# A change to a kernel

A Trainium2 kernel in raw Bass. Each change is traced through the code before it is run; then its result is given, and at the end why.

## The inputs

From the reference program:

~~~python
kernel_name = 'mk_sandwich_d1_jaxref_r4_12094c'
_drawn_inputs = setup_inputs
def setup_inputs(seed: int=0):
    np.random.seed(seed)
    _w = jnp.asarray
    def _L0_attn_setup():
        import jax, jax.numpy as jnp
        import numpy as np
        N_HEAD = 16
        HEAD_SIZE = 256
        EMBED = 256
        MULTI_HEAD_SIZE = HEAD_SIZE // N_HEAD
        B, S = (4, 512)
        key = jax.random.key(seed)
        k1, k2, k3, k4 = jax.random.split(key, 4)
        x = jax.random.normal(k1, (B, S, EMBED), dtype=jnp.float32)
        w_qkv = jax.random.normal(k2, (3 * HEAD_SIZE, EMBED), dtype=jnp.float32) * 0.02
        w_proj = jax.random.normal(k3, (EMBED, HEAD_SIZE), dtype=jnp.float32) * 0.02
        b_proj = jax.random.normal(k4, (EMBED,), dtype=jnp.float32) * 0.02
        return {'x': x, 'w_qkv': w_qkv, 'w_proj': w_proj, 'b_proj': b_proj}
    _L0_attn_in = _L0_attn_setup()
    def _L0_ffn_setup():
        import jax, jax.numpy as jnp
        import numpy as np
        E = 16
        F_C = 2.0
        D = 256
        I = 4 * D
        IS = 2 * D
        B, S = (4, 256)
        key = jax.random.key(seed)
        ks = jax.random.split(key, 8)
        w = 0.02
        return {'hidden_states': jax.random.normal(ks[0], (B, S, D), dtype=jnp.float32), 'gate_w': jax.random.normal(ks[1], (E, D), dtype=jnp.float32) * w, 'Wg': jax.random.normal(ks[2], (E, I, D), dtype=jnp.float32) * w, 'Wu': jax.random.normal(ks[3], (E, I, D), dtype=jnp.float32) * w, 'Wd': jax.random.normal(ks[4], (E, D, I), dtype=jnp.float32) * w, 'Sg': jax.random.normal(ks[5], (IS, D), dtype=jnp.float32) * w, 'Su': jax.random.normal(ks[6], (IS, D), dtype=jnp.float32) * w, 'Sd': jax.random.normal(ks[7], (D, IS), dtype=jnp.float32) * w}
    _L0_ffn_in = _L0_ffn_setup()
    _d = {'L0_attn_x': _L0_attn_in['x'], 'L0_attn_w_qkv': _L0_attn_in['w_qkv'], 'L0_attn_w_proj': _L0_attn_in['w_proj'], 'L0_attn_b_proj': _L0_attn_in['b_proj'], 'L0_ffn_gate_w': _L0_ffn_in['gate_w'], 'L0_ffn_Wg': _L0_ffn_in['Wg'], 'L0_ffn_Wu': _L0_ffn_in['Wu'], 'L0_ffn_Wd': _L0_ffn_in['Wd'], 'L0_ffn_Sg': _L0_ffn_in['Sg'], 'L0_ffn_Su': _L0_ffn_in['Su'], 'L0_ffn_Sd': _L0_ffn_in['Sd']}
    _x0 = _d['L0_attn_x']
    _d['L0_attn_x'] = jax.random.normal(jax.random.fold_in(jax.random.key(seed), 1), (8, 1024, 256), dtype=_x0.dtype)
    del _x0
    return _d
def setup_inputs(seed=0):
    import zlib
    import numpy as np
    out = dict(_drawn_inputs(seed))
    spreads = {}
    factors = {}
    for name, (base, spread) in spreads.items():
        noise = np.random.default_rng([zlib.crc32(name.encode()), seed]).standard_normal(out[name].shape)
        drawn = base * np.exp(spread * noise) if base else spread * noise
        out[name] = jnp.asarray(drawn.astype(out[name].dtype))
    for name, factor in factors.items():
        out[name] = (out[name] * factor).astype(out[name].dtype)
    return out
~~~

## The kernel

This version passes the check below. Parts that the changes do not touch are left out, as marked.

~~~python
import numpy as np
from contextlib import ExitStack
import concourse.bass as bass
from concourse import mybir
F32 = mybir.dt.float32
F32R = mybir.dt.float32r
BF16 = mybir.dt.bfloat16
I32 = mybir.dt.int32
ALU = mybir.AluOpType
ACT = mybir.ActivationFunctionType
AX = mybir.AxisListType
NB, S, D = 8, 1024, 256
T = NB * S
P = 128
E = 16
CAP = 2 * T // E
I_EXP, I_SH = 4 * D, 2 * D
KD = D // P
# ... lines 19 to 24 left out
def wait(eng, sem, value):
    if isinstance(value, int) and value <= 0:
        return
    eng.wait_ge(sem, value)
def mm3(pe, out, w_hi, w_lo, x_hi, x_lo, first, last):
    pe.matmul(out, w_hi, x_hi, start=first, stop=False)
    pe.matmul(out, w_hi, x_lo, start=False, stop=False)
    return pe.matmul(out, w_lo, x_hi, start=False, stop=last)
def layernorm_scale(v, part, mv, ve, y, shift, t, n):
    if part == 0:
        v.tensor_scalar(ve, mv[:, 0:n, 1], EPS, None, ALU.add)
        v.drain()
        v.tensor_scalar(y.bitcast(I32), ve.bitcast(I32), -0.5, 1597463007.0, ALU.mult, ALU.add)
        v.drain()
    for _ in range(1 + part):
        v.tensor_tensor(t, y, y, ALU.mult)
        v.drain()
        v.scalar_tensor_tensor(t, t, -0.5, ve, ALU.mult, ALU.mult)
        v.drain()
        last = v.scalar_tensor_tensor(y, t, 1.5, y, ALU.add, ALU.mult)
        v.drain()
    if part == 1:
        last = v.scalar_tensor_tensor(shift, mv[:, 0:n, 0], -1.0, y, ALU.mult, ALU.mult)
# ... lines 48 to 50 left out
def setup(nc, io, c):
    with ExitStack() as ctx:
# ... lines 53 to 55 left out
        ps = ctx.enter_context(nc.psum_tensor("ps_m", [P, KD, 512], F32))
        sem = lambda n: ctx.enter_context(nc.semaphore(n))
# ... lines 58 to 68 left out
        def _(g):
            g.memset(c.ident[:, :], 0.0)
            g.drain()
# ... lines 72 to 74 left out
        def _(pe):
            pe.wait_ge(s_ld["wq"], 16)
            pe.wait_ge(s_ld["wk"], 16)
            for m in range(KD):
                for k in range(KD):
                    i = pe.matmul(ps[:, m, 0:D], raw["wq"][:, k, m * P:(m + 1) * P], raw["wk"][:, k, :],
# ... lines 81 to 83 left out
        def _(a):
            a.wait_ge(s_m, 1)
            a.activation(mf[:, :, :], ps[:, :, 0:D], ACT.Copy, scale=0.25).then_inc(s_mf, 1)
        @blk.vector
        def _(v):
            for n, dst in (("wv", c.wv), ("wp", c.wp), ("m", c.m)):
# ... lines 90 to 96 left out
                v.drain()
                v.tensor_tensor(dst[1][:, :, :], src[:, :, :], dst[0][:, :, :].bitcast(F32), ALU.subtract)
def attention(nc, io, c):
    with ExitStack() as ctx:
# ... lines 101 to 125 left out
        sem = lambda n: ctx.enter_context(nc.semaphore(n))
# ... lines 127 to 368 left out
        def stats(v, src, n, part):
# ... lines 370 to 373 left out
            if part == 2:
                v.drain()
                for t in range(NT):
                    v.bn_aggr(mv[n][:, t, :], st[n][:, t, :])
                v.drain()
            return layernorm_scale(v, part - 2, mv[n], ve[:, :], rs[n][:, :], shift[n][:, :], tmp[:, :], NT)
        @blk.vector
        def _(v):
# ... lines 382 to 385 left out
            def body(R):
# ... lines 387 to 412 left out
                def gate_shift():
# ... lines 414 to 416 left out
                    v.drain()
                    v.tensor_tensor(SM[:, :, :], lg, gmax[:, :].unsqueeze(2).to_broadcast([P, NT, E]),
                                    ALU.subtract).then_inc(s_sm, 1)
                def gate_scores():
                    wait(v, s_sme, r - 1)
                    v.tensor_reduce(gsum[:, :], SM[:, :, :], AX.X, ALU.add)
                    v.drain()
                    v.reciprocal(gsum[:, :], gsum[:, :])
                    v.drain()
                    v.tensor_tensor(XNB[:, :, D:ROW], SM[:, :, :], gsum[:, :].unsqueeze(2).to_broadcast([P, NT, E]), ALU.mult)
                    v.drain()
                    v.tensor_copy(c.SC[:, :, bass.ds(2 * (r - 2), 2), :].rearrange("p j h e -> p h j e"),
# ... lines 429 to 435 left out
                def ln_y(part):
                    if part == 0:
                        v.drain()
# ... lines 439 to 459 left out
                for step in range(NT + 3 if R.attn else 0):
                    i0, i1, i3 = step, step - 1, step - 3
                    if i3 >= 0:
                        wait(v, s_oh, 8 * r + i3 + 1)
                        v.scalar_tensor_tensor(O[1][:, i3, :], psO[:, 0:D], rinv[:, i3:i3 + 1], O[0][:, i3, :].bitcast(F32),
                                               ALU.mult, ALU.subtract).then_inc(s_ol, 1)
# ... lines 466 to 475 left out
                            wait(v, s_pth, 2 * (8 * r + i1) + h + 1)
                            v.tensor_tensor(PT[1][:, i1 % 2, 4 * h:4 * h + 4, :],
                                            psPT[:, h * 512:(h + 1) * 512].rearrange("p (t c) -> p t c", t=4),
                                            PT[0][:, i1 % 2, 4 * h:4 * h + 4, :].bitcast(F32), ALU.subtract).then_inc(s_ptl, 1)
                    task(step, 1)
                    if step == 1 and R.gate:
                        gate_scores()
                if not R.attn:
                    if R.gate:
                        gate_scores()
                    if R.post:
                        for part in range(4):
                            ln_y(part)
                        for part in range(4):
                            ln_x1(part)
            rounds(v, body)
        @blk.gpsimd
        def _(g):
            def add_x(r):
                for h in range(2):
                    wait(g, s_yn, 2 * (r - 1) + h + 1)
                    x = X[:, (r - 1) % XS, 4 * h:4 * h + 4, :]
                    g.tensor_tensor(x, x, Y[:, 4 * h:4 * h + 4, :], ALU.add).then_inc(s_x1, 1)
            def body(R):
                r = R.r
                if R.post:
                    add_x(r)
            rounds(g, body)
SL = 32
NG = NU * E
SC_N = 4 * NG
CW = SC_N // GROUPS // 2
NBIT = 30
# ... lines 509 to 515 stand in the diff
        self.junk = sb("junk", [P, SC_N], BF16)
        self.cnt = sb("cnt", [P, 1])
        self.off, self.cand, self.BT = sb("off", [P, 1], I32), sb("cand", [P, 1], I32), sb("BT", [P, NBIT + 4], I32)
        self.same = sb("same", [P, P])
        self.mcol, self.mrow = sb("mcol", [P, P], I32), sb("mrow", [P, 1], I32)
        self.mcolf, self.mrowf = sb("mcolf", [P, P]), sb("mrowf", [P, 1])
        self.ones, self.incl, self.strict, self.identb = (sb(n, [P, P], BF16) for n in ("ones", "incl", "strict", "identb"))
        self.MT = sb("MT", [P, 2, SC_N], BF16)
        self.MK = sb("MK", [P, 4, 2, NG], BF16)
        self.RK = sb("RK", [P, 4, 2, NG])
        self.tot = [sb(f"tot{n}", [P, 2, NU, E]) for n in range(2)]
        self.PRE = sb("PRE", [P, 2, NG])
        self.digit = sb("digit", [P, SC_N], I32)
        self.LO, self.HI = (sb(n, [P, GROUPS, SC_N // GROUPS], BF16) for n in ("LO", "HI"))
        self.TV, self.TVi = sb("TV", [P, SC_N // GROUPS], BF16), sb("TVi", [P, SC_N // GROUPS], I32)
        self.pcol_i, self.pcol = sb("pcol_i", [P, 1], I32), sb("pcol", [P, 1])
        self.VI = sb("VI", [P, SL, CW], BF16)
        self.lo1 = sb("lo1", [P, 2, CW // GE, SL, GE], BF16)
        self.hi1 = sb("hi1", [P, SL, CW], BF16)
        self.val = sb("val", [P, 2, 2, SL, CW], BF16)
        self.vi, self.vu, self.vj = (sb(n, [P, 2, GE * SL], I32) for n in ("vi", "vu", "vj"))
        self.LS = sb("LS", [P, GROUPS, GE, SL], I32)
        self.s_const, self.s_sct, self.s_scv = sem("s_const"), sem("s_sct"), sem("s_scv")
        self.s_cnt, self.s_sum = sem("s_cnt"), sem("s_sum")
        self.s_mask, self.s_mt, self.s_mk = sem("s_mask"), sem("s_mt"), sem("s_mk")
        self.s_tot, self.s_totc, self.s_rank, self.s_rkc = sem("s_tot"), sem("s_totc"), sem("s_rank"), sem("s_rkc")
        self.s_dig, self.s_digc = sem("s_dig"), sem("s_digc")
        self.s_lo1, self.s_hi1 = sem("s_lo1"), sem("s_hi1")
        self.s_vp, self.s_vta, self.s_vtb = sem("s_vp"), sem("s_vta"), sem("s_vtb")
# ... lines 545 to 570 stand in the diff
                for f in table[s]:
                    f(eng)
    def pool(self, g):
        g.iota(self.mcol[:, :], [[1, P]], base=0, channel_multiplier=0)
        g.iota(self.mrow[:, :], [[0, 1]], base=0, channel_multiplier=1)
        g.iota(self.pcol_i[:, :], [[0, 1]], base=0, channel_multiplier=1)
        g.iota(self.TVi[:, :], [[NU, 4], [1, NU], [0, GE]], base=0, channel_multiplier=0)
        g.memset(self.ones[:, :], 1.0)
        for i in range(NBIT + 4):
            g.memset(self.BT[:, i:i + 1], 1 << (NBIT - 1 - i) if i < NBIT else 0)
        for v in range(SL):
            g.memset(self.VI[:, v, :], float(v))
        g.drain().then_inc(self.s_const, 1)
        for k in range(2 * GROUPS):
            if k >= 2:
                g.wait_ge(self.s_mul, 2 * (k - 1))
            g.wait_ge(self.s_hi1, 2 * k + 2)
            g.tensor_tensor(self.val[:, k % 2, 1, SL // 2:SL, :], self.hi1[:, SL // 2:SL, :], self.tile_numbers(k, SL // 2),
                            ALU.mult).then_inc(self.s_vtb, 1)
    def cols(self, k):
        return k // 2, slice(k % 2 * CW, (k % 2 + 1) * CW)
    def tile_numbers(self, k, n):
        return self.TV[:, self.cols(k)[1]].unsqueeze(1).to_broadcast([P, n, CW])
    def count(self, v, i):
        v.tensor_scalar(self.junk[:, :], self.SCT[:, :], self.cand[:, 0:1].bitcast(F32), 0.0, ALU.is_ge, ALU.add,
                        accum_out=self.cnt[:, 0:1]).then_inc(self.s_cnt, 1)
    def sum(self, pe, i):
        wait(pe, self.s_cnt, i + 1)
# ... lines 599 to 611 stand in the diff
        if not isinstance(s, int):
# ... lines 613 to 631 stand in the diff
    def p_sct(self, pe):
        for h in range(2):
            for j in range(4):
                i = pe.transpose(self.ps[:, h, j * P:(j + 1) * P], self.c.SC[:, j, 8 * h:8 * h + 8, :].rearrange("p u e -> p (u e)"),
                                 self.c.ident[:, :])
        i.then_inc(self.s_sct, 1)
    def a_sct(self, a):
        a.wait_ge(self.s_sct, 1)
        a.activation(self.SCT[:, :], self.ps[:, :, :].rearrange("p h c -> p (h c)"), ACT.Copy).then_inc(self.s_scv, 1)
    def v_const(self, v):
        v.wait_ge(self.s_const, 1)
        v.tensor_copy(self.mcolf[:, :], self.mcol[:, :])
        v.tensor_copy(self.mrowf[:, :], self.mrow[:, :])
        v.tensor_copy(self.pcol[:, :], self.pcol_i[:, :])
        v.tensor_copy(self.TV[:, :], self.TVi[:, :])
        v.tensor_copy(self.identb[:, :], self.c.ident[:, :])
        v.tensor_copy(self.cand[:, :], self.BT[:, 0:1])
        v.drain()
        v.tensor_scalar(self.incl[:, :], self.mcolf[:, :], self.mrowf[:, 0:1], None, ALU.is_ge)
        v.tensor_scalar(self.strict[:, :], self.mcolf[:, :], self.mrowf[:, 0:1], None, ALU.is_gt)
        v.tensor_scalar(self.mcol[:, :], self.mcol[:, :], E - 1, None, ALU.bitwise_and)
        v.tensor_scalar(self.mrow[:, :], self.mrow[:, :], E - 1, None, ALU.bitwise_and)
        v.drain()
        v.tensor_copy(self.mcolf[:, :], self.mcol[:, :])
        v.tensor_copy(self.mrowf[:, :], self.mrow[:, :])
        v.drain()
        v.tensor_scalar(self.same[:, :], self.mcolf[:, :], self.mrowf[:, 0:1], None, ALU.is_equal)
        v.wait_ge(self.s_scv, 1)
        v.drain()
    def v_masks(self, v):
        thr = self.cand[:, 0:1].bitcast(F32)
        v.tensor_scalar(self.MT[:, 0, :], self.SCT[:, :], thr, None, ALU.is_gt)
        v.tensor_scalar(self.MT[:, 1, :], self.SCT[:, :], thr, None, ALU.is_equal).then_inc(self.s_mask, 1)
    def p_masks(self, pe):
        pe.wait_ge(self.s_mask, 1)
        for k in range(2):
            out = self.ps[:, k, :].bitcast(BF16)
# ... lines 669 to 671 left out
    def a_mk(self, a):
        a.wait_ge(self.s_mt, 1)
        for k in range(2):
            for h in range(2):
                i = a.activation(self.MK[:, :, k, h * P:(h + 1) * P],
                                 self.ps[:, k, :].bitcast(BF16)[:, h * 512:(h + 1) * 512].rearrange("p (j q) -> p j q", j=4), ACT.Copy)
# ... lines 678 to 680 left out
    def p_tot(self, pe):
        pe.wait_ge(self.s_mk, 1)
        for j in range(4):
            i = pe.matmul(self.ps[:, 0, :], self.ones[:, :], self.mk(j), start=(j == 0), stop=(j == 3))
        i.then_inc(self.s_tot, 1)
    def a_tot(self, a):
        a.wait_ge(self.s_tot, 1)
        a.activation(self.tot[0][:, :, :, :].rearrange("p k u e -> p (k u e)"), self.ps[:, 0, :], ACT.Copy).then_inc(self.s_totc, 1)
    def p_rank(self, pe, js):
        for j in js:
            pe.wait_ge(self.s_totc, 1)
            if j >= 1:
                wait(pe, self.s_rkc, j - 1)
            for jj in range(4):
                i = pe.matmul(self.ps[:, (j + 1) % 2, :], (self.incl if jj < j else self.strict)[:, :], self.mk(jj),
                              start=(jj == 0), stop=(jj == 3))
            i.then_inc(self.s_rank, 1)
    def a_rank(self, a, js):
        for j in js:
            a.wait_ge(self.s_rank, j + 1)
            a.activation(self.RK[:, j, :, :].rearrange("p k n -> p (k n)"), self.ps[:, (j + 1) % 2, :], ACT.Copy).then_inc(self.s_rkc, 1)
    def v_prefix(self, v):
        v.wait_ge(self.s_totc, 1)
        cur, step = 0, 1
        while step < NU:
# ... lines 706 to 708 left out
            v.drain()
            cur, step = 1 - cur, 2 * step
        self.inc = self.tot[cur]
    def v_ahead(self, v):
# ... lines 713 to 715 left out
        v.drain()
        v.tensor_tensor(pre[:, 1, :, :], pre[:, 1, :, :], inc[:, 0, NU - 1:NU, :].to_broadcast([P, NU, E]), ALU.add)
        v.drain()
    def v_rank(self, v):
# ... lines 720 to 722 left out
        v.drain()
    def v_slot(self, v):
        for k in range(2):
            v.scalar_tensor_tensor(self.RK[:, :, k, :], self.RK[:, :, k, :], -4096.0, self.MK[:, :, k, :], ALU.add, ALU.mult)
        v.drain()
    def v_slot2(self, v):
        v.tensor_tensor(self.RK[:, :, 0, :], self.RK[:, :, 0, :], self.RK[:, :, 1, :], ALU.add)
        v.drain()
        v.tensor_scalar(self.SCT[:, :].bitcast(I32).rearrange("p (j n) -> p j n", j=4), self.RK[:, :, 0, :], 4096.0, None, ALU.add)
        v.drain()
    def v_digits(self, v):
        slot = self.SCT[:, :].bitcast(I32)
        v.tensor_scalar(self.digit[:, :], slot, 5, None, ALU.logical_shift_right)
        v.drain()
        v.tensor_scalar(slot, slot, SL - 1, None, ALU.bitwise_and).then_inc(self.s_dig, 1)
    def a_digits(self, a):
# ... lines 739 to 763 left out
    def v_valt(self, v, k):
        v.wait_ge(self.s_hi1, 2 * k + 2)
        v.tensor_tensor(self.val[:, k % 2, 1, 0:SL // 2, :], self.hi1[:, 0:SL // 2, :], self.tile_numbers(k, SL // 2),
                        ALU.mult).then_inc(self.s_vta, 1)
    def a_valp(self, a, k, h):
        a.wait_ge(self.s_hi1, 2 * k + h + 1)
        if h == 0:
            wait(a, self.s_mul, 2 * (k - 1))
        n = slice(h * SL // 2, (h + 1) * SL // 2)
        a.activation(self.val[:, k % 2, 0, n, :], self.hi1[:, n, :], ACT.Copy, scale=self.pcol[:, 0:1]).then_inc(self.s_vp, 1)
    def p_lists(self, pe, k, h):
        g = k // 2
        if h == 0:
            pe.wait_ge(self.s_lo1, 2 * k + 2)
            pe.wait_ge(self.s_vp, 2 * k + 2)
            pe.wait_ge(self.s_vta, k + 1)
            pe.wait_ge(self.s_vtb, k + 1)
            if k % 2 == 0:
                wait(pe, self.s_dec, g - 1)
        tiles = CW // GE
        for t in range(h * tiles // 2, (h + 1) * tiles // 2):
            cols = slice(t * GE, (t + 1) * GE)
            i = pe.matmul(self.ps[:, g % 2, 0:2 * SL * GE], self.lo1[:, k % 2, t, :, :].rearrange("p v e -> p (v e)"), self.val[:, k % 2, :, :, cols],
                          start=(k % 2 == 0 and t == 0), stop=(k % 2 == 1 and t == tiles - 1))
        i.then_inc(self.s_mul, 1)
    def a_dec(self, a, g):
        a.wait_ge(self.s_mul, 4 * (g + 1))
        wait(a, self.s_ls, g)
        a.activation(self.vi[:, :, :].rearrange("m a (e h) -> m a h e", e=GE),
                     self.ps[:, g % 2, 0:2 * SL * GE].rearrange("m (a h e) -> m a h e", a=2, e=GE), ACT.Copy).then_inc(self.s_dec, 1)
    def v_dec(self, v, g):
        v.wait_ge(self.s_dec, g + 1)
        u, j = self.vu[:, 0, :], self.vj[:, 0, :]
        v.tensor_scalar(u, self.vi[:, 1, :], NU - 1, None, ALU.bitwise_and)
        v.tensor_scalar(j, self.vi[:, 1, :], 4, None, ALU.logical_shift_right)
        v.drain()
        v.scalar_tensor_tensor(j, self.vi[:, 0, :], 4.0, j, ALU.mult, ALU.add)
# ... lines 801 to 807 stand in the diff
                         self.LS[e:e + GE * (SL - 1) + 1:GE, :, e, :]).then_inc(self.s_lst, 16)
        sp.wait_ge(self.s_lst, 16 * GE)
        sp.dma_start(self.c.IDX[:, :, :], self.io["LIST"].rearrange("e (p c) -> p e c", p=P)).then_inc(self.s_lst, 16)
        sp.wait_ge(self.s_lst, 16 * (GE + 1))
def mlp(nc, io, c, shared):
    NI = (I_SH if shared else I_EXP) // P
    N = NB if shared else E
    W_N = 1 if shared else 2
    SLOTS = NI + 2
    with ExitStack() as ctx:
        tag = "sh_" if shared else "ex_"
        sb = lambda n, s, d=F32: ctx.enter_context(nc.sbuf_tensor(tag + n, s, d))
        pair = lambda n, s: (sb(n + "_hi", s, F32R), sb(n + "_lo", s, F32R))
        wg = [pair(f"wg{i}", [P, KD, NI * P]) for i in range(W_N)]
        wu = [pair(f"wu{i}", [P, KD, NI * P]) for i in range(W_N)]
        wd = pair("wd", [P, NI, D])
        XT = [pair(f"XT{i}", [P, KD, 512]) for i in range(2)]
        GL, HF = sb("GL", [P, 2, 512]), sb("HF", [P, 2, 512])
        H = pair("H", [P, SLOTS, 512])
        OUT = sb("OUT", [P, 8, D])
        lists = None
        psG = ctx.enter_context(nc.psum_tensor(tag + "psG", [P, 2, 512], F32))
        psU = ctx.enter_context(nc.psum_tensor(tag + "psU", [P, 2, 512], F32))
        psX = ctx.enter_context(nc.psum_tensor(tag + "psXT", [P, 2, 512], F32))
        psD = ctx.enter_context(nc.psum_tensor(tag + "psD", [P, 2, 512], F32))
        sem = lambda n: ctx.enter_context(nc.semaphore(tag + n))
        s_up, s_gelu, s_mul, s_hhi, s_hlo = (sem(n) for n in ("s_up", "s_gelu", "s_mul", "s_hhi", "s_hlo"))
        s_dn, s_ev = sem("s_dn"), sem("s_ev")
        s_xt, s_xhi, s_xlo = sem("s_xt"), sem("s_xhi"), sem("s_xlo")
        s_raw = {n: sem("s_raw_" + n) for n in "gud"}
        s_whi = {n: sem("s_whi_" + n) for n in "gud"}
        s_wlo = {n: sem("s_wlo_" + n) for n in "gud"}
        EV0 = 2
        if shared:
# ... lines 842 to 844 left out
            lists = TopK(nc, io, c, sb, sem, psX)
            spare = lists.lo1[:, :, :, :, :].rearrange("p b t v e -> p (b t v e)").bitcast(F32)
            raw = {w: spare[:, i * NI * D:(i + 1) * NI * D] for i, w in enumerate("gud")}
        else:
            raw = {w: sb("raw_" + w, [P, NI * D])[:, :] for w in "gud"}
# ... lines 850 to 856 left out
        def slot(tb, it):
            return it if tb == 0 or it >= 2 else NI + it
        def units(body):
            def run(eng):
                if shared:
                    body(0, 0, False)
                    with eng.Fori(1, 4) as n:
                        body(n, 0, False)
                    for n in range(4, N):
                        body(n, 0, n == N - 1)
                    return
                for q in range(2):
                    body(q, q, False)
                with eng.Fori(1, N // 2 - 1) as r:
                    for q in range(2):
                        body(2 * r + q, q, False)
                for q in range(2):
                    body(N - 2 + q, q, q == 1)
            return run
        def schedule(n, q, last, step, down):
            for tb in range(2):
                h = 2 * n + tb
                for it in range(2, NI):
                    step(n, h, q, tb, it)
                if not (last and tb):
                    n2, q2, tb2 = (n, q, 1) if tb == 0 else (n + 1, 1 - q, 0)
                    for it in range(2):
                        step(n2, h + 1, q2, tb2, it)
                down(n, h, q, tb)
        @blk.tensor
        def _(pe):
            def turn(n, h, q, tb, dk):
                if tb == 0 and dk == 0:
                    wait(pe, s_ga[q], 128 * (n // 2 + 1) if isinstance(n, int) else 64 * (n + 2 - q))
                wait(pe, s_xlo, 2 * h + dk - 1)
                for t in range(4):
                    i = pe.transpose(psX[:, dk, t * P:(t + 1) * P], XG[q][:, 4 * tb + t, dk * P:(dk + 1) * P], c.ident[:, :])
                i.then_inc(s_xt, 1)
            def step(n, h, q, tb, it):
                s = NI * h + it
                if tb == 0 and (not shared or isinstance(n, int)):
                    if it % 2 == 0:
                        u = 0 if shared else n
                        quarter = it * 4 // NI if shared else it // 2
                        for w in "gu":
                            wait(pe, s_wlo[w], 4 * u + quarter + 1)
                    elif shared:
                        for w in "gu":
                            wait(pe, s_wlo[w], it + 1)
                if it == 0:
                    wait(pe, s_xlo, 2 * (h + 1))
                wait(pe, s_mul, s - 1)
                cols = slice(it * P, (it + 1) * P)
                for ps, w in ((psG, wg), (psU, wu)):
                    w_hi, w_lo = w[q % W_N]
# ... lines 912 to 917 stand in the diff
                    if not (isinstance(n2, int) and n2 >= N):
                        turn(n2, h + 1, q2, tb2, it - 3)
                if lists:
                    lists.pe_step(pe, s)
            def down(n, h, q, tb):
                wait(pe, s_hlo, NI * (h + 1))
                if tb == 0 and (not shared or isinstance(n, int)):
                    wait(pe, s_wlo["d"], 4 if shared else 4 * (n + 1))
                for t in range(4):
                    wait(pe, s_ev, EV0 + 4 * h + t - 1)
                    for it in range(NI):
                        z = slot(tb, it)
# ... lines 930 to 935 stand in the diff
            if shared:
                for w in "gud":
                    wait(pe, s_wlo[w], 4)
            for it in range(2):
# ... lines 940 to 946 stand in the diff
                cut = lambda t: t[:, quarter * a:(quarter + 1) * a, :]
                return cut(raw[w].rearrange("p (i n) -> p i n", n=D)), cut(wd[0]), cut(wd[1])
            a = NI * P // 4
            cut = lambda t: t[:, :, quarter * a:(quarter + 1) * a]
            hi, lo = (wg if w == "g" else wu)[q % W_N]
            return cut(raw[w].rearrange("p (k n) -> p k n", k=KD)), cut(hi), cut(lo)
        def w_hi(a, w, n, q, quarter):
            src, hi, _ = weight_part(w, q, quarter)
            if quarter == 0:
                wait(a, s_raw[w], 16 * (n + 1))
                if w == "d":
                    wait(a, s_dn, 8 * n)
                else:
                    wait(a, s_up, 2 * NI * (n - 1) if isinstance(n, int) else NI * 2 * (n - 1))
            a.activation(hi, src, ACT.Copy).then_inc(s_whi[w], 1)
        def w_lo(v, w, n, q, quarter):
            src, hi, lo = weight_part(w, q, quarter)
            wait(v, s_whi[w], 4 * n + quarter + 1)
            v.tensor_tensor(lo, src, hi.bitcast(F32), ALU.subtract).then_inc(s_wlo[w], 1)
        def weight_task(n, tb, it, last):
            if shared:
                return None
            if tb == 0:
                return ("d", 0, it - 2) if 2 <= it < 6 else None
            if last:
                return None
            return ("g", 1, it) if it < 4 else ("u", 1, it - 4)
        def x_part(h, tb, dk):
            src = XR[:, tb, dk, :] if shared else psX[:, dk, :]
            return src, XT[tb][0][:, dk, :], XT[tb][1][:, dk, :]
        def x_hi(a, n, h, tb, dk):
            src, hi, _ = x_part(h, tb, dk)
            if dk == 0:
                wait(a, s_up, NI * (h - 1))
# ... lines 981 to 990 left out
        def next_x(f, eng, n, h, tb, it):
            if it in XAT:
                n2, tb2 = (n, 1) if tb == 0 else (n + 1, 0)
                if not (isinstance(n2, int) and n2 >= N):
# ... lines 995 to 997 left out
        def _(a):
            a.sem_inc(s_ev, EV0)
            def part_hi(h, tb, it):
                wait(a, s_mul, NI * h + it + 1)
                if it == 2:
                    wait(a, s_dn, 4 * h)
                a.activation(H[0][:, slot(tb, it), :], HF[:, it % 2, :], ACT.Copy).then_inc(s_hhi, 1)
            def step(n, h, q, tb, it, last=False):
                s = NI * h + it
                wait(a, s_up, s + 1)
                wait(a, s_mul, s - 1)
                a.activation(GL[:, it % 2, :], psG[:, it % 2, :], ACT.Gelu).then_inc(s_gelu, 1)
                if it:
                    part_hi(h, tb, it - 1)
                elif not (isinstance(s, int) and s == 0):
                    part_hi(h - 1, 1 - tb, NI - 1)
                task = weight_task(n, tb, it, isinstance(n, int) and n == N - 1)
                if task:
                    w_hi(a, task[0], n + task[1], (q + task[1]) % 2, task[2])
                next_x(x_hi, a, n, h, tb, it)
                if lists:
                    lists.act_step(a, s)
            def down(n, h, q, tb):
                if isinstance(h, int) and h == 2 * N - 1:
                    part_hi(h, tb, NI - 1)
                for t in range(4):
                    z = 4 * tb + t
                    wait(a, s_dn, 4 * h + t + 1)
                    if t == 0:
                        if shared:
                            wait(a, s_st[tb], 16 * n)
                        elif tb == 0:
                            wait(a, s_tw, n + 1)
# ... lines 1031 to 1036 stand in the diff
            for dk in range(KD):
                x_hi(a, 0, 0, 0, dk)
            for it in range(2):
# ... lines 1040 to 1046 stand in the diff
                wait(v, s_hhi, NI * h + it + 1)
                v.tensor_tensor(H[1][:, slot(tb, it), :], HF[:, it % 2, :],
                                H[0][:, slot(tb, it), :].bitcast(F32), ALU.subtract).then_inc(s_hlo, 1)
            def scores_of(n, q):
                wait(v, s_ga[q], 128 * (n // 2 + 1) if isinstance(n, int) else 64 * (n + 2 - q))
                wait(v, s_ev, EV0 + 8 * (n - 1) if not (isinstance(n, int) and n < 2) else 0)
                v.tensor_copy(TW[q][:, :], XG[q][:, :, bass.ds(D + n, 1)].rearrange("p t o -> p (t o)")).then_inc(s_tw, 1)
            def step(n, h, q, tb, it):
                s = NI * h + it
                wait(v, s_gelu, s + 1)
                if not (isinstance(s, int) and s < 2):
                    wait(v, s_hlo, s - 1)
                v.tensor_tensor(HF[:, it % 2, :], psU[:, it % 2, :], GL[:, it % 2, :], ALU.mult).then_inc(s_mul, 1)
                if it:
                    part_lo(h, tb, it - 1)
                elif not (isinstance(s, int) and s == 0):
                    part_lo(h - 1, 1 - tb, NI - 1)
                task = weight_task(n, tb, it, isinstance(n, int) and n == N - 1)
                if task:
                    w_lo(v, task[0], n + task[1], (q + task[1]) % 2, task[2])
                got = next_x(x_lo, v, n, h, tb, it)
                if lists:
                    lists.vec_step(v, s)
                if got and not shared and it == XAT[1] and got[1] == 0:
                    scores_of(got[0], 1 - q)
# ... lines 1072 to 1077 stand in the diff
            for dk in range(KD):
                x_lo(v, 0, 0, 0, dk)
            if not shared:
                scores_of(0, 0)
            for it in range(2):
# ... lines 1083 to 1089 stand in the diff
                for w, name in (("g", "sg"), ("u", "su"), ("d", "sd")):
                    sp.dma_start(raw[w], io[name].rearrange("p a n -> p (a n)")).then_inc(s_raw[w], 16)
                def load(n, tb):
                    wait(sp, s_xlo, 2 * (2 * n + tb - 1))
                    sp.dma_start(XR[:, tb, :, :], io["XN2T"][n][:, :, tb * 512:(tb + 1) * 512]).then_inc(s_xr[tb], 16)
                def store(n, tb):
                    wait(sp, s_ev, EV0 + 4 * (2 * n + tb + 1))
                    sp.dma_start(io["ACC"].rearrange("(n h p j) d -> n h p (j d)", n=NB, h=2, p=P)[n][tb],
                                 OUT[:, 4 * tb:4 * tb + 4, :].rearrange("p j d -> p (j d)")).then_inc(s_st[tb], 16)
                for tb in range(2):
                    load(0, tb)
                def body(n, q, last):
                    for tb in range(2):
                        if not last:
                            load(n + 1, tb)
                        store(n, tb)
# ... lines 1106 to 1115 stand in the diff
                def load(w, name, n):
                    wait(sp, s_wlo[w], 4 * n)
                    wait(sp, s_whi[w], 4 * n)
                    sp.dma_start(raw[w], io[name].rearrange("e p a n -> e p (a n)")[n]).then_inc(s_raw[w], 16)
                load("g", "wg", 0)
                load("u", "wu", 0)
                load("d", "wd", 0)
                def body(n, q, last):
                    if not last:
                        load("g", "wg", n + 1)
                        load("u", "wu", n + 1)
                        load("d", "wd", n + 1)
                units(body)(sp)
            s_pass = sem("s_pass")
            @blk.gpsimd
            def _(g):
                def pass_wait(s, value):
                    wait(g, s, value)
                    g.sem_inc(s_pass, 1)
                def gather(n, q):
                    wait(g, s_xt, 4 * (n - 1))
                    wait(g, s_tw, n - 1)
                    if not (isinstance(n, int) and n < 2):
                        wait(g, s_sc[q], 64 * (n - q))
                    g.tensor_copy(GI[q][:, :], c.IDX[:, bass.ds(n, 1), :].rearrange("p o c -> p (o c)")).then_inc(s_gi, 1)
                    pass_wait(s_gi, n + 1)
                    for t in range(8):
                        g.indirect_dma_start(out=XG[q][:, t, :], out_offset=None, in_=io["XN"],
                                             in_offset=bass.IndirectOffsetOnAxis(ap=GI[q][:, t:t + 1], axis=0)).then_inc(s_ga[q], 16)
                def scatter(n, q, tb):
                    for t in range(4 * tb, 4 * tb + 4):
                        if t == 0:
                            wait(g, s_sc[1 - q], 64 * (n - q) + 128 * q)
                        pass_wait(s_ev, EV0 + 8 * n + t + 1)
                        g.indirect_dma_start(out=io["ACC"], out_offset=bass.IndirectOffsetOnAxis(ap=GI[q][:, t:t + 1], axis=0),
# ... lines 1151 to 1158 left out
                for q in range(2):
                    g.wait_ge(s_sc[q], 64 * N)
def output(nc, io, c):
    with ExitStack() as ctx:
# ... lines 1163 to 1169 left out
        sem = lambda n: ctx.enter_context(nc.semaphore(n))
# ... lines 1171 to 1198 left out
        def _(v):
            for b in range(NB):
# ... lines 1201 to 1205 left out
                v.drain()
                for t in range(NT):
                    v.bn_aggr(mv[b % 2][:, t, :], st[b % 2][:, t, :])
                v.drain()
# ... lines 1210 to 1227 left out
def build(nc, io, phases="abcde", taps=None):
    with ExitStack() as ctx:
# ... lines 1230 to 1233 left out
        c.IDX = sb("IDX", [P, E, CAP // P], I32)
# ... lines 1235 to 1247 left out
def layouts(i):
# ... lines 1249 to 1252 left out
    return {
# ... lines 1254 to 1257 left out
        "wg": etiles(a["L0_ffn_Wg"]), "wu": etiles(a["L0_ffn_Wu"]), "wd": etiles(a["L0_ffn_Wd"]),
        "sg": tiles(a["L0_ffn_Sg"].T), "su": tiles(a["L0_ffn_Su"].T), "sd": tiles(a["L0_ffn_Sd"].T),
    }
def kernel(**inputs):
    import concourse.bacc as bacc
    from concourse.bass_utils import run_bass_kernel_spmd as run
    arrays = {f"{n}_in": v for n, v in layouts(inputs).items()}
    nc = bacc.Bacc("TRN2", target_bir_lowering=False, num_devices=1)
    io = {n[:-3]: nc.dram_tensor(n, v.shape, mybir.dt.from_np(v.dtype), kind="ExternalInput").ap() for n, v in arrays.items()}
    io["out"] = nc.dram_tensor("out_dram", (T, D), F32, kind="ExternalOutput").ap()
    for n, shape, dt in (("XN", (T, ROW), F32), ("X1", (T, D), F32), ("XN2T", (NB, P, KD, S), F32), ("ACC", (T, D), F32),
                         ("LIST", (E, CAP), I32)):
        io[n] = nc.dram_tensor(n, shape, dt).ap()
    build(nc, io)
    r = run(nc, [arrays], core_ids=[0])
    return r.results[0]["out_dram"].reshape(NB, S, D)
~~~

## The check

Each version is built for the chip and then run in the instruction-level simulator with its race detector on. The run must end, and the outputs must be finite and agree with the reference within bounds. A version can fail by a data race, a semaphore race, a deadlock, NaN or inf, wrong values, a read of memory that it has not written, or a refusal by the build. The simulator fills memory that was never written with NaN and refuses most reads of bytes that still belong to an earlier tile. The race detector takes semaphore waits and drains, with what follows from them, as order. Queue order serves between TensorE's matmuls and transposes, except in the row-tile case below; on another engine it does not order a compute instruction's write after an earlier compute instruction's read, whatever the distance. It also counts as data races, when nothing orders them, two engines on one PSUM bank and 32-partition quadrant, reads included; two matmuls from different row tiles of one tiling mode into one bank and quadrant; and two Pool instructions in which different Q7 cores both read or both write the same 16 partitions, the cores being counted from each operand's start partition. A wait on an engine's compute instruction covers its earlier compute instructions. Most reads of SBUF or PSUM bytes last written under another tensor's name are refused, padding included.

## Change 1, to the kernel above

~~~diff
--- before.py
+++ after.py
@@ -509,7 +509,7 @@
 class TopK:
     FIRST_COUNT = 3
     MASKS = FIRST_COUNT + 31
-    CHUNKS = MASKS + 10
+    CHUNKS = MASKS + 7
     def __init__(self, nc, io, c, sb, sem, ps):
         self.io, self.c, self.ps = io, c, ps
         self.SCT = sb("SCT", [P, SC_N])
@@ -545,26 +545,28 @@
         self.s_mul, self.s_dec, self.s_ls = sem("s_lmul"), sem("s_dec"), sem("s_ls")
         self.s_lst = sem("s_lst")
         H = SL // 2
-        self.vec = {2: [self.v_const], self.MASKS: [self.v_masks],
-                    self.MASKS + 4: [self.v_prefix], self.MASKS + 5: [self.v_ahead], self.MASKS + 6: [self.v_rank],
-                    self.MASKS + 7: [self.v_slot], self.MASKS + 8: [self.v_slot2], self.MASKS + 9: [self.v_digits]}
-        self.act = {1: [self.a_sct], self.MASKS + 2: [self.a_mk], self.MASKS + 3: [self.a_tot, lambda a: self.a_rank(a, (0,))],
-                    self.MASKS + 4: [lambda a: self.a_rank(a, (1, 2))], self.MASKS + 5: [lambda a: self.a_rank(a, (3,))],
-                    self.MASKS + 9: [self.a_digits]}
-        self.pe = {1: [self.p_sct], self.MASKS + 1: [self.p_masks], self.MASKS + 3: [self.p_tot, lambda e: self.p_rank(e, (0,))],
-                   self.MASKS + 4: [lambda e: self.p_rank(e, (1, 2))], self.MASKS + 5: [lambda e: self.p_rank(e, (3,))]}
+        M = self.MASKS
+        self.vec = {2: [self.v_const], M: [self.v_masks], M + 2: [self.v_prefix], M + 3: [self.v_ahead],
+                    M + 4: [self.v_rank], M + 5: [self.v_slot], M + 6: [self.v_slot2, self.v_digits]}
+        self.act = {1: [self.a_sct], M + 1: [self.a_mk], M + 2: [self.a_tot, lambda a: self.a_rank(a, (0,))],
+                    M + 3: [lambda a: self.a_rank(a, (1, 2))], M + 3.5: [lambda a: self.a_rank(a, (3,))],
+                    M + 6: [self.a_digits]}
+        self.pe = {1: [self.p_sct], M + 1: [self.p_masks], M + 2: [self.p_tot, lambda e: self.p_rank(e, (0,))],
+                   M + 3: [lambda e: self.p_rank(e, (1, 2))], M + 3.5: [lambda e: self.p_rank(e, (3,))]}
         put = lambda table, step, f: table.setdefault(step, []).append(f)
+        places = [x for s in range(self.CHUNKS, 4 * self.CHUNKS) for x in [s] + [s + 0.5] * (4 if s % 4 == 1 else 0)]
+        later = lambda place, n: sorted(set(x for x in places if x > place))[n - 1]
         for k in range(2 * GROUPS):
-            at = lambda piece: self.CHUNKS + (5 * k + piece) // 2
+            at = lambda piece: places[5 * k + piece]
             for h in range(2):
                 put(self.vec, at(h), lambda v, k=k, h=h: self.v_lo1(v, k, h))
                 put(self.vec, at(2 + h), lambda v, k=k, h=h: self.v_hi1(v, k, h))
-                put(self.act, at(3) + h, lambda a, k=k, h=h: self.a_valp(a, k, h))
-                put(self.pe, at(3) + 2 + h, lambda e, k=k, h=h: self.p_lists(e, k, h))
+                put(self.act, at(2 + h), lambda a, k=k, h=h: self.a_valp(a, k, h))
+                put(self.pe, later(at(4), 2 + h), lambda e, k=k, h=h: self.p_lists(e, k, h))
             put(self.vec, at(4), lambda v, k=k: self.v_valt(v, k))
             if k % 2:
-                put(self.act, at(3) + 4, lambda a, k=k: self.a_dec(a, k // 2))
-                put(self.vec, at(3) + 4, lambda v, k=k: self.v_dec(v, k // 2))
+                put(self.act, later(at(4), 4), lambda a, k=k: self.a_dec(a, k // 2))
+                put(self.vec, later(at(4), 4), lambda v, k=k: self.v_dec(v, k // 2))
     def run(self, table, eng, step, rest=False):
         for s in sorted(table):
             if (s > step) if rest else (s == step):
@@ -599,13 +601,10 @@
         pe.matmul(self.ps[:, 0, 0:1], self.same[:, :], self.cnt[:, 0:1], start=True, stop=True).then_inc(self.s_sum, 1)
     def update(self, v, i):
         wait(v, self.s_sum, i + 1)
-        v.tensor_scalar(self.off[:, :], self.ps[:, 0, 0:1], float(CAP), None, ALU.is_lt)
-        v.drain()
-        v.tensor_tensor(self.off[:, :], self.off[:, :], self.BT[:, bass.ds(i, 1)], ALU.mult)
-        v.drain()
-        v.tensor_tensor(self.cand[:, :], self.cand[:, :], self.off[:, :], ALU.bitwise_xor)
-        v.drain()
-        v.tensor_tensor(self.cand[:, :], self.cand[:, :], self.BT[:, bass.ds(i + 1, 1)], ALU.bitwise_or)
+        v.scalar_tensor_tensor(self.off[:, :], self.ps[:, 0, 0:1], float(CAP), self.BT[:, bass.ds(i, 1)], ALU.is_lt, ALU.mult)
+        v.drain()
+        v.scalar_tensor_tensor(self.cand[:, :], self.cand[:, :], self.BT[:, bass.ds(i + 1, 1)], self.off[:, :],
+                               ALU.bitwise_or, ALU.bitwise_xor)
         v.drain()
     def vec_step(self, v, s):
         first, n = self.FIRST_COUNT, self.MASKS
@@ -613,19 +612,17 @@
             self.update(v, s - first - 1)
             self.count(v, s - first)
             return
-        if first < s <= n:
+        if first < s < n:
             self.update(v, s - first - 1)
         if first <= s < n:
             self.count(v, s - first)
         self.run(self.vec, v, s)
+    def pe_middle(self, pe, s):
+        if not isinstance(s, int) or self.FIRST_COUNT < s - 1 < self.MASKS:
+            self.sum(pe, s - self.FIRST_COUNT - 2)
     def pe_step(self, pe, s):
-        first, n = self.FIRST_COUNT, self.MASKS
-        if not isinstance(s, int):
-            self.sum(pe, s - first - 1)
-            return
-        if first < s <= n:
-            self.sum(pe, s - first - 1)
-        self.run(self.pe, pe, s)
+        if isinstance(s, int):
+            self.run(self.pe, pe, s)
     def act_step(self, a, s):
         if isinstance(s, int):
             self.run(self.act, a, s)
@@ -801,7 +798,7 @@
         v.drain()
         v.scalar_tensor_tensor(self.LS[:, g, :, :].rearrange("m e h -> m (e h)"), u, 512.0, j, ALU.mult, ALU.add)
         v.drain().then_inc(self.s_ls, 1)
-    def sync(self, sp):
+    def store(self, sp):
         sp.wait_ge(self.s_ls, GROUPS)
         for e in range(GE):
             sp.dma_start(self.io["LIST"].rearrange("(g e) (l h) -> e l g h", e=GE, l=SL)[e],
@@ -912,6 +909,8 @@
                     for k in range(KD):
                         i = mm3(pe, ps[:, it % 2, :], w_hi[:, k, cols], w_lo[:, k, cols],
                                 XT[tb][0][:, k, :], XT[tb][1][:, k, :], k == 0, k == KD - 1)
+                    if lists and w is wg:
+                        lists.pe_middle(pe, s)
                 i.then_inc(s_up, 1)
                 if not shared and it in (3, 4):
                     n2, q2, tb2 = (n, q, 1) if tb == 0 else (n + 1, 1 - q, 0)
@@ -930,6 +929,8 @@
                         i = mm3(pe, psD[:, t % 2, 0:D], H[0][:, z, t * P:(t + 1) * P], H[1][:, z, t * P:(t + 1) * P],
                                 wd[0][:, it, :], wd[1][:, it, :], it == 0, it == NI - 1)
                     i.then_inc(s_dn, 1)
+                if lists and isinstance(h, int):
+                    lists.run(lists.pe, pe, NI * (h + 1) + 1.5)
             if not shared:
                 for dk in range(KD):
                     turn(0, 0, 0, 0, dk)
@@ -940,7 +941,7 @@
                 step(0, 0, 0, 0, it)
             units(lambda n, q, last: schedule(n, q, last, step, down))(pe)
             if lists:
-                lists.run(lists.pe, pe, 2 * NI * N - 1, True)
+                lists.run(lists.pe, pe, 2 * NI * N + 1.5, True)
         def weight_part(w, q, quarter):
             if w == "d":
                 a = NI // 4
@@ -1031,6 +1032,8 @@
                             wait(a, s_sc[1 - q], 64 * (n - q) + 128 * q)
                     scale = 1.0 if shared else TW[q][:, z:z + 1]
                     a.activation(OUT[:, z, :], psD[:, t % 2, 0:D], ACT.Copy, scale=scale).then_inc(s_ev, 1)
+                if lists and isinstance(h, int):
+                    lists.run(lists.act, a, NI * (h + 1) + 1.5)
             for w in "gud" if shared else "gu":
                 for quarter in range(4):
                     w_hi(a, w, 0, 0, quarter)
@@ -1040,7 +1043,7 @@
                 step(0, 0, 0, 0, it)
             units(lambda n, q, last: schedule(n, q, last, step, down))(a)
             if lists:
-                lists.run(lists.act, a, 2 * NI * N - 1, True)
+                lists.run(lists.act, a, 2 * NI * N + 1.5, True)
         @blk.vector
         def _(v):
             def part_lo(h, tb, it):
@@ -1072,6 +1075,8 @@
             def down(n, h, q, tb):
                 if isinstance(h, int) and h == 2 * N - 1:
                     part_lo(h, tb, NI - 1)
+                if lists and isinstance(h, int):
+                    lists.run(lists.vec, v, NI * (h + 1) + 1.5)
             for w in "gud" if shared else "gu":
                 for quarter in range(4):
                     w_lo(v, w, 0, 0, quarter)
@@ -1083,7 +1088,7 @@
                 step(0, 0, 0, 0, it)
             units(lambda n, q, last: schedule(n, q, last, step, down))(v)
             if lists:
-                lists.run(lists.vec, v, 2 * NI * N - 1, True)
+                lists.run(lists.vec, v, 2 * NI * N + 1.5, True)
         if shared:
             @blk.sync
             def _(sp):
@@ -1106,10 +1111,10 @@
                 units(body)(sp)
                 for tb in range(2):
                     sp.wait_ge(s_st[tb], 16 * N)
-                lists.sync(sp)
             @blk.gpsimd
             def _(g):
                 lists.pool(g)
+                lists.store(g)
         else:
             @blk.sync
             def _(sp):
~~~

### Trace

1. Hunks in order.
 - `CHUNKS` goes from MASKS+10 to MASKS+7.
 - The step tables gain half steps, `places` and `later`.
 - `update` goes from four ops to two on `off`, `cand`, `BT`.
 - `vec_step` drops one update.
 - `pe_middle` moves `sum` (psX bank 0, `s_cnt`, `s_sum`) between the wg and wu matmuls.
 - `sync` becomes `store`, run on Pool (`LS`, LIST, `IDX`, `s_lst`).
 - `down` on PE, ACT and Vector runs half-step entries.
 - The final `rest` threshold becomes 65.5.

2. Sizes. SC is read as 4 j by 16 u by 16 e, so NU=16, NG=256, SC_N=1024. A stationary `lo1` tile has SL*GE columns and `LS` rows run `e:e+GE*(SL-1)+1:GE`, which fits GE=4, GROUPS=4, CW=128. Shared mode has NI=4, N=8, so steps s run 0..63. Static s: 0..9; `Fori(1, 4)` covers 10..33 symbolically; static again from 34 = MASKS.

3. Does the bisection keep its counts? Vector runs count(i) at s=i+3, i=0..30, and update(s-4) for 3<s<34, i=0..29. `pe_middle` runs sum(s-5): s=5..9 gives 0..4, the loop gives 5..28, s=34 passes `3 < 33 < 34` and gives 29, s=35 fails. That is thirty sums for thirty updates. The dropped update(30) used BT[30] and BT[31], both memset to 0, so it changed nothing.

4. Can update block PE? Vector step s waits for sum(s-4), which sits inside PE step s+1. PE step s+1 first needs `s_mul` ≥ s, and mul(s) precedes `vec_step`. At it==0 it also needs `s_xlo`; `next_x` precedes `vec_step` too. At s=5, PE must pass `down(0)`, which waits `s_hlo` 4, met by `part_lo` in Vector step 4, and `s_ev` from ACT, which waits on nothing later in Vector. At s=33, sum(29) is in PE step 34, needing mul(32). No cycle forms.

5. Bank 0 of psX: sum(i) waits for count(i), issued after update(i-1) read the bank, so the increment covers that read. count(i+1) overwrites `cnt` after update(i) waited on sum(i). psG and psU groups are in other banks, so the sum's start flag cannot clear their bits; the Trainium skill's page on PSUM confines the clear to the written bank.

6. Is the new arithmetic legal and equal? First op: PSUM float input, immediate 1024, SBUF int32 `BT` column, is_lt then mult. There is one PSUM tensor, and the result is 0 or a power of two, exact in fp32. Second: (cand | BT[i+1]) ^ off. off holds only bit i of the ladder and BT[i+1] a different bit or none, so the order of or and xor does not matter. An int32 pointer scalar under bitwise ops: the Trainium skill's page on DVE scalar operands says a 4-byte pointer scalar reaches the lane as raw bits. A drain stands between the two ops and after the second.

7. Middle chain. Masks at Vector 34 read `cand` after update(29)'s drain. PE 35 `p_masks` waits `s_mask`; ACT 35 `a_mk` waits `s_mt`; PE 36 `p_tot` waits `s_mk` and writes bank 0; ACT 36 `a_tot` reads it. `p_rank(0)` writes bank 1, whose reader `a_mk` is finished. PE 37: j=1 takes bank 0 after `s_totc`; j=2 takes bank 1 after `s_rkc` 1. At 37.5 (h=8, 4*9+1.5), j=3 takes bank 0 after `s_rkc` 2. Each wait is met by an entry reachable at the same or an earlier place.

8. Does `v_rank` at 38 see rank 3? Its first lines are left out. Vector step 38 waits `s_gelu` 39 regardless; gelu(38) follows ACT's 37.5 entry on ACT, and a wait covers earlier instructions. Ordered either way. `v_slot2` ends in a drain before `v_digits` reads SCT in the same step, and `v_masks`' read of SCT lies behind `v_prefix` drains.

9. Places by hand: 41, 41.5×4, 42–45, 45.5×4, 46–49, 49.5×4, and so on. Vector pieces: k0 41,41.5×4; k1 42,43,44,45,45.5; k2 45.5×3,46,47; k3 48,49,49.5×3; k4 49.5,50,51,52,53; k5 53.5×4,54; k6 55,56,57,57.5×2; k7 57.5×2,58,59,60. `p_lists`: 43,44 | 47,48 | 49,49.5 | 51,52 | 54,55 | 56,57 | 59,60 | 61.5,62. Decodes: 49, 53, 57.5, 63.

10. Is any place skipped? Steps 64 and 65 never occur, and the rest run takes only places above 65.5. The latest entry is 63 and 61.5 is h=14's down, so nothing is lost.

11. Reuse waits. The slot of `val` for k needs `s_mul` 2(k-1). valp(4,0) at 51 needs 6, reached at PE 49.5; valp(7,0) at 58 needs 12, reached at PE 57. The bodies of `v_lo1` and `v_hi1` are left out. If `v_lo1` waits the same count, the tightest is lo1(4,0) at 49.5 against `p_lists(2,1)` at PE 49.5, whose h=0 half at 49 needs valt(2) at 47, valp(2) at 45.5 and 46, and Pool's product. All come earlier. PE's `down` before it needs `s_hlo` 48 from Vector step 48. That closes.

12. hi1 overwrites: valt(1), lo1(2,0), hi1(2,0) now sit side by side at 45.5. Does a queue gap vanish that ordered valt's read? Before, valt(0) at the end of step 46 and hi1(1,0) in step 47 had between them waits on `s_hlo` 46, gelu(47) and part_hi(46), all from instructions ahead of valt(0). None covered it. The printed lines cannot show the order inside `v_hi1`; for valt(0) and hi1(1,0) the old spacing supplied none.

13. Decode banks: `p_lists(4,0)` at 54 waits `s_dec` 1 (ACT 49); `p_lists(6,0)` at 59 waits 2 (ACT 53). a_dec(2) at 57.5 needs `s_mul` 12 from PE 57 and `s_ls` 2 from Vector 53. At 57.5 both queues put decode ahead of the k6 pieces, consistently.

14. Pool store: after `vtb` k=7 it waits `s_ls` 4, issues four int32 DMAs with no cast, waits 64, loads IDX, waits 80. Full counts, as the Trainium skill's DMA page requires. The engine that issues the DMAs and waits for them changes, from SP to Pool.

15. Weighing: no fault was reached. The riskiest access is the int32 pointer scalar with a register offset in `update`, closed by `ALU.bitwise_or, ALU.bitwise_xor` on raw bits; next is the unseen `v_hi1`. The forecast is a pass.

Verdict before the run: it passes the check (chance of passing: 82 in 100).

### Result

The version passed the check.

## Why change 1 passed

A near version deadlocked:

~~~text
DeadlockException: Deadlock detected!
simulate(): machine quiescent with 43 timeline(s) still parked — deadlock:
  core 0 I-6330: parked on SemWait { wait: SyncWait { sync_type: semaphore, id: 176, ant_name: Some("sh_s_mask"), wait_mode: sem_ge_imm, wait_value: Some(1), wait_reg: None }, receive_overhead_ns: 29 }
  core 0 I-7712: parked on SemWai
~~~

From that version to this one:

~~~diff
--- before.py
+++ after.py
@@ -547,5 +547,5 @@
         H = SL // 2
         M = self.MASKS
-        self.vec = {2: [self.v_const], M - 0.5: [self.v_masks], M + 2: [self.v_prefix], M + 3: [self.v_ahead],
+        self.vec = {2: [self.v_const], M: [self.v_masks], M + 2: [self.v_prefix], M + 3: [self.v_ahead],
                     M + 4: [self.v_rank], M + 5: [self.v_slot], M + 6: [self.v_slot2, self.v_digits]}
         self.act = {1: [self.a_sct], M + 1: [self.a_mk], M + 2: [self.a_tot, lambda a: self.a_rank(a, (0,))],
~~~

The new half-step entries run only where `down` reaches them, and `down` is gated: `if lists and isinstance(h, int)` before `lists.run(lists.vec, v, NI * (h + 1) + 1.5)`. With NI = 4, bodies 1 to 3 sit in `Fori(1, 4)`, so h = 2 to 7 is symbolic and the places 13.5, 17.5, 21.5, 25.5, 29.5 and 33.5 are never run.

The near version put `v_masks` at `M - 0.5` = 33.5, the place of h = 7. The integer steps never equal 33.5, and the final call runs only places above 65.5. So `v_masks` was never emitted and nothing incremented `s_mask`. The message shows a wait on `sh_s_mask` for 1, likely `pe.wait_ge(self.s_mask, 1)` in `p_masks`; the simulator then reports 43 parked timelines.

Here `M: [self.v_masks]` puts it at step 34. The loop's trailing `step(n2, h + 1, q2, tb2, it)` ends at s = 33, and body 4 begins with a static s = 34, so `vec_step` runs the entry after update 29 at s = 33. Every half place still used, 37.5 and 41.5 upward, has h = 8 or more and is static.

The deciding rule comes from the printed code; the message confirms the missing increment.

On a chip. No chip run of this version is shown, and a pass in the simulator leaves that open.

The trace in hindsight. The forecast was right. Step 2 decided it, with "static again from 34 = MASKS", which makes the `v_masks` entry reachable. Step 10 asked whether a place is skipped but checked only the end of the schedule; it did not test the `isinstance(h, int)` gate at the loop's half places.



Steps 8, 11 and 12 rested partly on left-out bodies. The pass settles in the simulator that `v_rank`, `v_lo1` and `v_hi1` raised no race, and that the int32 pointer scalar of step 6 was accepted with values in bounds.

To carry over. When work is keyed to places that run only under a static-index test, list which places fall inside the symbolic loop and check that each table key lands on one that is emitted, since a missed key leaves its semaphore without an increment.
